# Operand splitting of the sampled weights in a raw-Bass sampled-softmax loss: Activation, Vector and Tensor engine hand-offs over PSUM and SBUF

A Trainium2 kernel in raw Bass, reviewed for correctness before it was run.

## The reference

~~~python
import numpy as np
import jax
import jax.numpy as jnp
def _softmax(x, axis=-1):
    return jax.nn.softmax(x, axis=axis)
def _gelu(x):
    return jax.nn.gelu(x, approximate=True)
def _silu(x):
    return jax.nn.silu(x)
def _sigmoid(x):
    return jax.nn.sigmoid(x)
def _layernorm(x, axis=-1, eps=1e-05):
    m = jnp.mean(x, axis=axis, keepdims=True)
    v = jnp.var(x, axis=axis, keepdims=True)
    return (x - m) / jnp.sqrt(v + eps)
def _scatter_add(tgt, idx, src, axis=0):
    return tgt.at[idx].add(src)
def _segment_sum(src, seg, n):
    return jax.ops.segment_sum(src, seg, n)
kernel_name = 'mk_rec_standalone_d1_rec_r8_748985'
def setup_inputs(seed: int=0):
    np.random.seed(seed)
    _w = jnp.asarray
    def _rec_inputs():
        import jax
        import jax.numpy as jnp
        _rk = jax.random.key(seed)
        r_movie_id = jax.random.randint(jax.random.fold_in(_rk, 1), (2048, 1), 145, 999883, jnp.int32)
        r_target_movie_id = jax.random.randint(jax.random.fold_in(_rk, 2), (2048, 1), 238, 999973, jnp.int32)
        return (r_movie_id, r_target_movie_id)
    r_movie_id, r_target_movie_id = _rec_inputs()
    def _L0_rec_setup():
        import jax, jax.numpy as jnp
        import numpy as np
        VOCAB = 125000
        EMBED = 64
        BATCH = 1024
        NUM_SAMPLED = 1024
        NEG_INF = -1000000000.0
        def _log_uniform_expected_count(ids, num_sampled, range_max):
            idsf = ids.astype(jnp.float32)
            p = (jnp.log(idsf + 2.0) - jnp.log(idsf + 1.0)) / jnp.log(float(range_max) + 1.0)
            return -jnp.expm1(num_sampled * jnp.log1p(-p))
        key = jax.random.key(seed)
        k1, k2, k3, k4, k5, k6 = jax.random.split(key, 6)
        movie_id = jax.random.randint(k1, (BATCH, 1), 0, VOCAB, dtype=jnp.int32)
        target_movie_id = jax.random.randint(k2, (BATCH, 1), 0, VOCAB, dtype=jnp.int32)
        sampled_ids = jax.random.randint(k3, (NUM_SAMPLED,), 0, VOCAB, dtype=jnp.int32)
        front_emb = jax.random.normal(k4, (VOCAB, EMBED), dtype=jnp.float32) * 0.05
        after_emb = jax.random.normal(k5, (VOCAB, EMBED), dtype=jnp.float32) * 0.05
        after_bias = jax.random.normal(k6, (VOCAB,), dtype=jnp.float32) * 0.05
        return {'movie_id': movie_id, 'target_movie_id': target_movie_id, 'sampled_ids': sampled_ids, 'front_emb': front_emb, 'after_emb': after_emb, 'after_bias': after_bias}
    _L0_rec_all = _L0_rec_setup()
    _L0_rec_in = {k: v for k, v in _L0_rec_all.items() if k in ('sampled_ids', 'front_emb', 'after_emb', 'after_bias')}
    del _L0_rec_all
    return {'r_movie_id': r_movie_id, 'r_target_movie_id': r_target_movie_id, 'L0_rec_sampled_ids': _L0_rec_in['sampled_ids'], 'L0_rec_front_emb': _L0_rec_in['front_emb'], 'L0_rec_after_emb': _L0_rec_in['after_emb'], 'L0_rec_after_bias': _L0_rec_in['after_bias']}
def reference(r_movie_id, r_target_movie_id, L0_rec_sampled_ids, L0_rec_front_emb, L0_rec_after_emb, L0_rec_after_bias):
    import jax
    import jax.numpy as jnp
    def _L0_rec_ref(movie_id, target_movie_id, sampled_ids, front_emb, after_emb, after_bias):
        import jax, jax.numpy as jnp
        import numpy as np
        VOCAB = 125000
        EMBED = 64
        BATCH = 1024
        NUM_SAMPLED = 1024
        NEG_INF = -1000000000.0
        def _log_uniform_expected_count(ids, num_sampled, range_max):
            idsf = ids.astype(jnp.float32)
            p = (jnp.log(idsf + 2.0) - jnp.log(idsf + 1.0)) / jnp.log(float(range_max) + 1.0)
            return -jnp.expm1(num_sampled * jnp.log1p(-p))
        inputs = front_emb[movie_id[:, 0]]
        labels = target_movie_id[:, 0]
        true_w = after_emb[labels]
        true_b = after_bias[labels]
        samp_w = after_emb[sampled_ids]
        samp_b = after_bias[sampled_ids]
        true_logits = jnp.sum(inputs * true_w, axis=-1) + true_b
        sampled_logits = jnp.einsum('bd,sd->bs', inputs, samp_w) + samp_b
        true_logits = true_logits - jnp.log(_log_uniform_expected_count(labels, NUM_SAMPLED, VOCAB))
        sampled_logits = sampled_logits - jnp.log(_log_uniform_expected_count(sampled_ids, NUM_SAMPLED, VOCAB))[None, :]
        hits = sampled_ids[None, :] == labels[:, None]
        sampled_logits = jnp.where(hits, sampled_logits + NEG_INF, sampled_logits)
        logits = jnp.concatenate([true_logits[:, None], sampled_logits], axis=1)
        loss = jax.nn.logsumexp(logits, axis=1) - logits[:, 0]
        return loss
    y = _L0_rec_ref(r_movie_id, r_target_movie_id, L0_rec_sampled_ids, L0_rec_front_emb, L0_rec_after_emb, L0_rec_after_bias)
    return y
_drawn_inputs = setup_inputs
def setup_inputs(seed=0):
    import zlib
    import numpy as np
    out = dict(_drawn_inputs(seed))
    spreads = {}
    factors = {'L0_rec_front_emb': 8.0, 'L0_rec_after_emb': 8.0, 'L0_rec_after_bias': 7.005}
    for name, (base, spread) in spreads.items():
        noise = np.random.default_rng([zlib.crc32(name.encode()), seed]).standard_normal(out[name].shape)
        drawn = base * np.exp(spread * noise) if base else spread * noise
        out[name] = jnp.asarray(drawn.astype(out[name].dtype))
    for name, factor in factors.items():
        out[name] = (out[name] * factor).astype(out[name].dtype)
    return out
~~~

## The kernel before

This version failed with a data race:

~~~text
PsumBankConflict: PSUM bank conflict (core 0): DVE READ(psum) and the earlier Activation READ(psum) both use PSUM bank 1, partitions 0-31, and nothing orders them: the earlier instruction is Activation instruction #9 and engine DVE is only synchronized with Activation instructions through #8. Two engines may not access one 2048-byte PSUM bank within the same 32-partition quadrant at the same time, reads included and whether or not their bytes overlap (here partitions 0-63 on Activation and 0-63 on DVE): the bank is one single-ported RAM per partition and the hardware does not arbitrate. On trn2 the NEFF runs to completion and NRT reports TRAINIUM_NC_ERROR_TYPE_PSUM_COLLISION (NRT_EXEC_COMPLETED_WITH_ERR, code 1004), a colliding read can return corrupted data and a colliding Activation or DVE write is mostly dropped; measured for every pairing of a PE write, an Activation read or write and a DVE read or write in one block, clean across quadrants and across banks. Order the two with a semaphore wait, or put them on different banks. (neuron-cc's scheduler fences such pairs, in a pass concourse does not run; Tile serializes the accesses to each PSUM bank.)
Prior Instruction I-403 : ACT TensorCopy out=[dt.float32r@wT_high_set+65792:[[1024, 64], [1, 256]]] in=[dt.float32@psum_set+512:[[4096, 64], [1, 256]]]  update:S[wT_high_ok]++1
[cut]
~~~

~~~python
import math
import numpy as np
import concourse.bass as bass
from concourse import mybir
from concourse.alu_op_type import AluOpType as ALU
from contextlib import ExitStack
P = 128
VOCAB = 125000
EMBED = 64
AUG = EMBED + 1
SAMPLES = 1024
BATCH = 2048
SAMPLE_TILES = SAMPLES // P
TILES = BATCH // P
NEG_INF = -1e9
BANK = 512
SLOTS = 3
QUARTERS = 4
CORR = SAMPLE_TILES + TILES
SPREAD = P * (CORR + TILES)
X_GROUPS = [(0, 1), (1, 2)] + [(t, t + 2) for t in range(2, TILES, 2)]
ACT_MASKS = (0, 1, 2, 3, 6, 9, 12, 15)
DOT = 4
SQRT_HALF = 0.70710677
LOG_P = (0.070376836, -0.1151461, 0.116769984)
LOG_Q = (-0.12420141, 0.14249323, -0.16668057)
LOG_R = (0.20000714, -0.24999994, 0.3333333)
LN2_LOW, LN2_HIGH = -0.00021219444, 0.6933594
def log_uniform_loss(nc, ids, sample_row, front, after, out):
    f32, f32r, i32 = mybir.dt.float32, mybir.dt.float32r, mybir.dt.int32
    ACT = mybir.ActivationFunctionType
    ctx = ExitStack()
    with ctx:
        def sb(name, shape, dt=f32):
            return ctx.enter_context(nc.sbuf_tensor(name, shape, dt))
        def sem(name):
            return ctx.enter_context(nc.semaphore(name))
        LAB = SAMPLE_TILES
        MOV = SAMPLE_TILES + TILES
        COLS = MOV + TILES
        id_cols = sb("id_cols", [P, COLS], i32)
        limits = sb("limits", [P, COLS], i32)
        wrap = sb("wrap", [P, COLS])
        wrapped = sb("wrapped", [P, COLS])
        rows = sb("rows", [P, COLS], i32)
        label = sb("label", [P, TILES])
        neg_label = sb("neg_label", [P, TILES])
        sample_ids = sb("sample_ids", [P, SAMPLES], i32)
        ident = sb("ident", [P, P])
        ln_big = sb("ln_big", [P, 1])
        w_rows = sb("w_rows", [P, SAMPLE_TILES, AUG])
        x_rows = sb("x_rows", [P, TILES, AUG])
        t_rows = sb("t_rows", [P, TILES, AUG])
        wT_high = sb("wT_high", [P, SAMPLES], f32r)
        wT_low = sb("wT_low", [P, SAMPLES], f32r)
        xT = sb("xT", [P, BATCH], f32r)
        b_cols = sb("b_cols", [P, SAMPLE_TILES])
        b_split = sb("b_split", [P, SAMPLE_TILES, 2], f32r)
        b_parts = sb("b_parts", [P, SAMPLES], f32r)
        ones = sb("ones", [P, P], f32r)
        masks = sb("masks", [P, TILES, SAMPLES])
        prod = sb("prod", [P, TILES, AUG])
        arg = sb("arg", [P, 2 * CORR])
        expo_i = sb("expo_i", [P, 2 * CORR], i32)
        mant_i = sb("mant_i", [P, 2 * CORR], i32)
        small = sb("small", [P, 2 * CORR])
        expo = sb("expo", [P, 2 * CORR])
        mant_small = sb("mant_small", [P, 2 * CORR])
        r = sb("r", [P, 2 * CORR])
        r2 = sb("r2", [P, 2 * CORR])
        r3 = sb("r3", [P, 2 * CORR])
        poly = sb("poly", [P, 2 * CORR])
        poly_q = sb("poly_q", [P, 2 * CORR])
        poly_r = sb("poly_r", [P, 2 * CORR])
        half = sb("half", [P, 2 * CORR])
        logs = sb("logs", [P, 2 * CORR])
        diff = sb("diff", [P, CORR])
        tries = sb("tries", [P, CORR])
        series = sb("series", [P, CORR])
        exp_tries = sb("exp_tries", [P, CORR])
        is_small = sb("is_small", [P, CORR], i32)
        count = sb("count", [P, CORR])
        below = sb("below", [P, CORR])
        log_count = sb("log_count", [P, CORR])
        lowest = sb("lowest", [P, TILES])
        sums = sb("sums", [P, TILES])
        log_sums = sb("log_sums", [P, TILES])
        base = sb("base", [P, TILES])
        dots = sb("dots", [P, TILES])
        gap = sb("gap", [P, TILES])
        neg_gap = sb("neg_gap", [P, TILES])
        ratio = sb("ratio", [P, TILES])
        rest = sb("rest", [P, TILES])
        loss = sb("loss", [P, TILES])
        psum = ctx.enter_context(nc.psum_tensor("psum", [P, 8, BANK], f32))
        def logits(t):
            return psum[:, 2 * (t % SLOTS):2 * (t % SLOTS) + 2, :].rearrange("p a n -> p (a n)")
        def x_bank(g):
            return 2 * SLOTS + g % 2
        def x_arrived(g):
            a, b = X_GROUPS[g]
            return 16 * (b - a)
        def x_cols(g):
            a, b = X_GROUPS[g]
            return slice(a * P, b * P)
        def group_of(t):
            return t if t < 2 else t // 2 + 1
        def w_cols(q):
            return slice(2 * q * P, (2 * q + 2) * P)
        ids_in = sem("ids_in")
        row_in = sem("row_in")
        limits_ok = sem("limits_ok")
        rows_ok = sem("rows_ok")
        pool_consts_ok = sem("pool_consts_ok")
        dve_consts_ok = sem("dve_consts_ok")
        ident_zero = sem("ident_zero")
        ident_ok = sem("ident_ok")
        labels_ok = sem("labels_ok")
        w_in = [sem(f"w_in{q}") for q in range(QUARTERS)]
        x_in = [sem(f"x_in{g}") for g in range(len(X_GROUPS))]
        t_in = [sem(f"t_in{k}") for k in range(TILES // DOT)]
        step = sem("step")
        tries_ok = sem("tries_ok")
        exp_tries_ok = sem("exp_tries_ok")
        count_ok = sem("count_ok")
        log_count_ok = sem("log_count_ok")
        w_turned = sem("w_turned")
        wT_high_ok = sem("wT_high_ok")
        wT_low_ok = sem("wT_low_ok")
        b_split_ok = sem("b_split_ok")
        b_turned = sem("b_turned")
        b_low_ok = sem("b_low_ok")
        b_high_ok = sem("b_high_ok")
        x_turned = sem("x_turned")
        x_high_ok = sem("x_high_ok")
        xT_ok = sem("xT_ok")
        logits_ok = sem("logits_ok")
        act_square = sem("act_square")
        act_mask = sem("act_mask")
        dve_mask = sem("dve_mask")
        lowest_ok = sem("lowest_ok")
        exp_ok = sem("exp_ok")
        log_sums_ok = sem("log_sums_ok")
        prod_ok = sem("prod_ok")
        neg_gap_ok = sem("neg_gap_ok")
        ratio_ok = sem("ratio_ok")
        rest_ok = sem("rest_ok")
        loss_ok = sem("loss_ok")
        out_ok = sem("out_ok")
        DVE_MASKS = [t for t in range(TILES) if t not in ACT_MASKS]
        block = ctx.enter_context(nc.Block())
        @block.sync
        def _(sp):
            sp.dma_start(id_cols[:, :], ids).then_inc(ids_in, 16)
            sp.dma_start(sample_ids[:, :], sample_row.rearrange("(a n) -> a n", a=1).to_broadcast([P, SAMPLES])
                         ).then_inc(row_in, 16)
            sp.wait_ge(loss_ok, 1)
            sp.dma_start(out.rearrange("(p t) -> p t", t=TILES), loss[:, :]).then_inc(out_ok, 16)
            sp.wait_ge(out_ok, 16)
        @block.gpsimd
        def _(pool):
            pool.iota(limits[:, :], pattern=[[P, COLS]], base=VOCAB - 1, channel_multiplier=1).then_inc(limits_ok, 1)
            pool.memset(ident[:, :], 0.0).then_inc(ident_zero, 1)
            pool.memset(x_rows[:, :, EMBED], 1.0).then_inc(pool_consts_ok, 1)
            pool.wait_ge(ident_zero, 1)
            pool.affine_select(out=ident[:, :], in_=ident[:, :], compare_op=ALU.not_equal, fill=1.0,
                               base=0, pattern=[[-1, P]], channel_multiplier=1).then_inc(ident_ok, 1)
            def gather(dst, table, col):
                return pool.indirect_dma_start(dst, None, table,
                                               bass.IndirectOffsetOnAxis(ap=rows[:, col:col + 1], axis=0))
            pool.wait_ge(rows_ok, 1)
            for j in range(SAMPLE_TILES):
                gather(w_rows[:, j, :], after, j).then_inc(w_in[j // 2], 16)
            for g in range(len(X_GROUPS)):
                for t in range(*X_GROUPS[g]):
                    gather(x_rows[:, t, 0:EMBED], front, MOV + t).then_inc(x_in[g], 16)
            for t in range(TILES):
                gather(t_rows[:, t, :], after, LAB + t).then_inc(t_in[t // DOT], 16)
        @block.tensor
        def _(pe):
            pe.wait_ge(ident_ok, 1)
            pe.wait_ge(dve_consts_ok, 1)
            def turn_w(q):
                pe.wait_ge(w_in[q], 32)
                for i in range(2):
                    m = nc.tensor.transpose(psum[0:EMBED, q, i * P:(i + 1) * P], w_rows[:, 2 * q + i, 0:EMBED],
                                            ident[:, :])
                m.then_inc(w_turned, 1)
            def turn_b(q):
                pe.wait_ge(b_split_ok, q + 1)
                for i in range(2):
                    j = 2 * (q % 2) + i
                    m = nc.tensor.transpose(psum[0:2, 4 + q // 2, j * P:(j + 1) * P],
                                            b_split[:, 2 * q + i, :].bitcast(f32), ident[:, :])
                m.then_inc(b_turned, 1)
            def turn_x(g):
                pe.wait_ge(x_in[g], x_arrived(g))
                if g >= 2:
                    pe.wait_ge(xT_ok, g - 1)
                for i, t in enumerate(range(*X_GROUPS[g])):
                    m = nc.tensor.transpose(psum[0:EMBED, x_bank(g), i * P:(i + 1) * P], x_rows[:, t, 0:EMBED],
                                            ident[:, :])
                m.then_inc(x_turned, 1)
            def keep_busy(n):
                for _ in range(n):
                    nc.tensor.matmul(psum[:, 7, :], ones[:, :], ones[:, 0:1].to_broadcast([P, BANK]),
                                     start=True, stop=True)
            def score(t):
                if t >= SLOTS:
                    pe.wait_ge(exp_ok, t - SLOTS + 1)
                x = xT[:, t * P:(t + 1) * P]
                for h in range(2):
                    if t == 0:
                        pe.wait_ge(wT_low_ok, 2 * h + 2)
                        pe.wait_ge((b_low_ok, b_high_ok)[h], 1)
                    part = slice(h * BANK, (h + 1) * BANK)
                    o = psum[:, 2 * (t % SLOTS) + h, :]
                    nc.tensor.matmul(o, x, wT_high[:, part], start=True, stop=False)
                    nc.tensor.matmul(o, x, wT_low[:, part], start=False, stop=False)
                    m = nc.tensor.matmul(o, ones[:, :], b_parts[:, part], start=False, stop=True)
                m.then_inc(logits_ok, 1)
            turn_w(0)
            keep_busy(2)
            turn_w(1)
            keep_busy(4)
            turn_w(2)
            turn_b(0)
            turn_b(1)
            keep_busy(3)
            turn_w(3)
            turn_b(2)
            turn_b(3)
            turn_x(0)
            for t in range(TILES):
                if t % 2 == 0 and 2 <= t < TILES - 2:
                    turn_x(group_of(t + 2))
                pe.wait_ge(xT_ok, group_of(t) + 1)
                score(t)
                if t == 0:
                    turn_x(1)
                    turn_x(group_of(2))
        @block.scalar
        def _(act):
            nc.scalar.preload_act_table_set("natural_log_exp_and_others")
            def square(t):
                nc.scalar.activation(masks[:, t, :], sample_ids[:, :], ACT.Square,
                                     bias=neg_label[:, t:t + 1], scale=1.0).then_inc(act_square, 1)
            def hit(t):
                act.wait_ge(act_square, ACT_MASKS.index(t) + 1)
                nc.scalar.activation(masks[:, t, :], masks[:, t, :], ACT.Exp, bias=ln_big[:, 0:1],
                                     scale=-256.0).then_inc(act_mask, 1)
            def raise_w(q):
                act.wait_ge(w_turned, q + 1)
                nc.scalar.copy(wT_high[0:EMBED, w_cols(q)], psum[0:EMBED, q, 0:2 * P]).then_inc(wT_high_ok, 1)
                nc.scalar.copy(wT_high[EMBED:, w_cols(q)], psum[0:EMBED, q, 0:2 * P]).then_inc(wT_high_ok, 1)
            def raise_x(g):
                act.wait_ge(x_turned, g + 1)
                n = x_cols(g).stop - x_cols(g).start
                nc.scalar.mul(xT[0:EMBED, x_cols(g)], psum[0:EMBED, x_bank(g), 0:n], -1.0).then_inc(x_high_ok, 1)
            def exps(t):
                act.wait_ge(lowest_ok, t + 1)
                nc.scalar.activation(logits(t), logits(t), ACT.Exp, bias=lowest[:, t:t + 1], scale=-1.0,
                                     accum_out=sums[:, t:t + 1]).then_inc(exp_ok, 1)
            act.wait_ge(row_in, 16)
            act.wait_ge(labels_ok, 1)
            square(0)
            hit(0)
            square(1)
            raise_w(0)
            hit(1)
            act.wait_ge(tries_ok, 1)
            nc.scalar.activation(exp_tries[:, :], tries[:, :], ACT.Exp, scale=-1.0).then_inc(exp_tries_ok, 1)
            raise_w(1)
            act.wait_ge(count_ok, 1)
            nc.scalar.activation(log_count[:, :], count[:, :], ACT.Ln).then_inc(log_count_ok, 1)
            square(2)
            raise_w(2)
            act.wait_ge(b_turned, 2)
            nc.scalar.copy(b_parts[0:2, 0:BANK], psum[0:2, 4, :]).then_inc(b_low_ok, 1)
            hit(2)
            raise_w(3)
            raise_x(0)
            raise_x(1)
            raise_x(2)
            square(3)
            hit(3)
            between = {0: (square, 6), 1: (hit, 6), 3: (square, 9), 4: (hit, 9), 6: (square, 12), 7: (hit, 12),
                       9: (square, 15), 10: (hit, 15)}
            for t in range(TILES):
                exps(t)
                if t % 2 == 0 and t + 4 < TILES:
                    raise_x(group_of(t + 4))
                if t in between:
                    make, u = between[t]
                    make(u)
            act.wait_ge(exp_ok, TILES)
            nc.scalar.activation(log_sums[:, :], sums[:, :], ACT.Ln).then_inc(log_sums_ok, 1)
            act.wait_ge(neg_gap_ok, 1)
            nc.scalar.activation(ratio[:, :], neg_gap[:, :], ACT.Exp).then_inc(ratio_ok, 1)
            act.wait_ge(ratio_ok, 1)
            nc.scalar.activation(rest[:, :], ratio[:, :], ACT.Ln, bias=1.0).then_inc(rest_ok, 1)
        @block.vector
        def _(dve):
            V = nc.vector
            linked = [0]
            def link(ins):
                linked[0] += 1
                ins.then_inc(step, 1)
                dve.wait_ge(step, linked[0])
            def make_mask(t):
                V.tensor_scalar(masks[:, t, :], sample_ids[:, :], label[:, t:t + 1], -NEG_INF, ALU.is_equal,
                                ALU.mult).then_inc(dve_mask, 1)
            def lower_w(q):
                for i, half_rows in enumerate((slice(0, EMBED), slice(EMBED, P))):
                    dve.wait_ge(wT_high_ok, 2 * q + i + 1)
                    m = V.tensor_tensor(wT_low[half_rows, w_cols(q)], psum[0:EMBED, q, 0:2 * P],
                                        wT_high[half_rows, w_cols(q)].bitcast(f32), ALU.subtract)
                m.then_inc(wT_low_ok, 1)
            def split_b(q):
                dve.wait_ge(w_in[q], 32)
                pair = slice(2 * q, 2 * q + 2)
                link(V.tensor_tensor(b_cols[:, pair], log_count[:, pair], w_rows[:, pair, EMBED], ALU.subtract))
                link(V.tensor_copy(b_split[:, pair, 0], b_cols[:, pair]))
                V.tensor_tensor(b_split[:, pair, 1], b_cols[:, pair], b_split[:, pair, 0].bitcast(f32),
                                ALU.subtract).then_inc(b_split_ok, 1)
            def lower_x(g):
                dve.wait_ge(x_high_ok, g + 1)
                n = x_cols(g).stop - x_cols(g).start
                V.scalar_tensor_tensor(xT[EMBED:, x_cols(g)], psum[0:EMBED, x_bank(g), 0:n], -1.0,
                                       xT[0:EMBED, x_cols(g)].bitcast(f32), ALU.mult, ALU.subtract).then_inc(xT_ok, 1)
            V.memset(b_parts[:, :].bitcast(f32), 0.0)
            V.memset(ones[:, :].bitcast(f32), 1.0).then_inc(dve_consts_ok, 1)
            V.memset(ln_big[:, :], math.log(-NEG_INF))
            dve.wait_ge(limits_ok, 1)
            dve.wait_ge(ids_in, 16)
            V.tensor_scalar(wrap[:, :], id_cols[:, :], 0.0, float(VOCAB), ALU.is_lt, ALU.mult)
            link(V.scalar_tensor_tensor(wrapped[:, :], id_cols[:, :], float(-VOCAB), limits[:, :], ALU.max, ALU.min))
            V.tensor_tensor(rows[:, :], wrapped[:, :], wrap[:, :], ALU.add).then_inc(rows_ok, 1)
            V.tensor_scalar(label[:, :], id_cols[:, LAB:MOV], 1.0, None, ALU.mult)
            V.tensor_scalar(neg_label[:, :], id_cols[:, LAB:MOV], -1.0, None, ALU.mult).then_inc(labels_ok, 1)
            V.tensor_scalar(below[:, :], id_cols[:, 0:CORR], 0.0, 3e38, ALU.min, ALU.mult)
            V.tensor_scalar(arg[:, 0:CORR], id_cols[:, 0:CORR], 1.0, None, ALU.add)
            link(V.tensor_scalar(arg[:, CORR:], id_cols[:, 0:CORR], 2.0, None, ALU.add))
            bits = arg[:, :].bitcast(i32)
            V.tensor_scalar(expo_i[:, :], bits, 23, None, ALU.logical_shift_right)
            link(V.tensor_scalar(mant_i[:, :], bits, 0x7fffff, 0x3f000000, ALU.bitwise_and, ALU.bitwise_or))
            m = mant_i[:, :].bitcast(f32)
            V.tensor_scalar(small[:, :], m, SQRT_HALF, None, ALU.is_lt)
            link(V.scalar_tensor_tensor(mant_small[:, :], m, SQRT_HALF, m, ALU.is_lt, ALU.mult))
            V.scalar_tensor_tensor(expo[:, :], expo_i[:, :], 126.0, small[:, :], ALU.subtract, ALU.subtract)
            link(V.scalar_tensor_tensor(r[:, :], m, 1.0, mant_small[:, :], ALU.subtract, ALU.add))
            V.tensor_scalar(poly[:, :], r[:, :], LOG_P[0], LOG_P[1], ALU.mult, ALU.add)
            V.tensor_scalar(poly_q[:, :], r[:, :], LOG_Q[0], LOG_Q[1], ALU.mult, ALU.add)
            V.tensor_scalar(poly_r[:, :], r[:, :], LOG_R[0], LOG_R[1], ALU.mult, ALU.add)
            link(V.tensor_tensor(r2[:, :], r[:, :], r[:, :], ALU.mult))
            V.tensor_tensor(poly[:, :], poly[:, :], r[:, :], ALU.mult)
            V.tensor_tensor(poly_q[:, :], poly_q[:, :], r[:, :], ALU.mult)
            V.tensor_tensor(poly_r[:, :], poly_r[:, :], r[:, :], ALU.mult)
            V.scalar_tensor_tensor(half[:, :], r2[:, :], -0.5, r[:, :], ALU.mult, ALU.add)
            link(V.tensor_tensor(r3[:, :], r2[:, :], r[:, :], ALU.mult))
            link(V.scalar_tensor_tensor(poly[:, :], poly[:, :], LOG_P[2], r3[:, :], ALU.add, ALU.mult))
            link(V.scalar_tensor_tensor(poly[:, :], poly_q[:, :], LOG_Q[2], poly[:, :], ALU.add, ALU.add))
            link(V.tensor_tensor(poly[:, :], poly[:, :], r3[:, :], ALU.mult))
            link(V.scalar_tensor_tensor(poly[:, :], poly_r[:, :], LOG_R[2], poly[:, :], ALU.add, ALU.add))
            link(V.tensor_tensor(poly[:, :], poly[:, :], r3[:, :], ALU.mult))
            link(V.scalar_tensor_tensor(poly[:, :], expo[:, :], LN2_LOW, poly[:, :], ALU.mult, ALU.add))
            link(V.tensor_tensor(half[:, :], half[:, :], poly[:, :], ALU.add))
            link(V.scalar_tensor_tensor(logs[:, :], expo[:, :], LN2_HIGH, half[:, :], ALU.mult, ALU.add))
            link(V.tensor_tensor(diff[:, :], logs[:, CORR:], logs[:, 0:CORR], ALU.subtract))
            log_range = math.log(VOCAB + 1.0)
            c = [SAMPLES / (n * log_range ** n) for n in range(1, 6)]
            link(V.tensor_scalar(tries[:, :], diff[:, :], c[4], c[3], ALU.mult, ALU.add))
            link(V.tensor_tensor(tries[:, :], tries[:, :], diff[:, :], ALU.mult))
            for n in (2, 1, 0):
                link(V.scalar_tensor_tensor(tries[:, :], tries[:, :], c[n], diff[:, :], ALU.add, ALU.mult))
            e = [(-1.0) ** n / math.factorial(n + 1) for n in range(7)]
            V.tensor_scalar(is_small[:, :], tries[:, :], 0.5, None, ALU.is_lt).then_inc(tries_ok, 1)
            link(V.tensor_scalar(series[:, :], tries[:, :], e[6], e[5], ALU.mult, ALU.add))
            link(V.tensor_tensor(series[:, :], series[:, :], tries[:, :], ALU.mult))
            for n in (4, 3, 2, 1, 0):
                link(V.scalar_tensor_tensor(series[:, :], series[:, :], e[n], tries[:, :], ALU.add, ALU.mult))
            dve.wait_ge(exp_tries_ok, 1)
            link(V.tensor_scalar(count[:, :], exp_tries[:, :], -1.0, 1.0, ALU.mult, ALU.add))
            link(V.copy_predicated(count[:, :], is_small[:, :], series[:, :]))
            V.tensor_tensor(count[:, :], count[:, :], below[:, :], ALU.add).then_inc(count_ok, 1)
            lower_w(0)
            lower_w(1)
            dve.wait_ge(log_count_ok, 1)
            split_b(0)
            split_b(1)
            dve.wait_ge(row_in, 16)
            make_mask(DVE_MASKS[0])
            lower_w(2)
            split_b(2)
            make_mask(DVE_MASKS[1])
            split_b(3)
            dve.wait_ge(b_turned, QUARTERS)
            V.tensor_copy(b_parts[0:2, BANK:], psum[0:2, 5, :]).then_inc(b_high_ok, 1)
            lower_w(3)
            lower_x(0)
            lower_x(1)
            def mask_and_reduce(t):
                dve.wait_ge(logits_ok, t + 1)
                if t in ACT_MASKS:
                    dve.wait_ge(act_mask, ACT_MASKS.index(t) + 1)
                else:
                    dve.wait_ge(dve_mask, DVE_MASKS.index(t) + 1)
                V.tensor_tensor_reduce(out=logits(t), in0=logits(t), in1=masks[:, t, :],
                                       scale=1.0, scalar=3e38, op0=ALU.add, op1=ALU.min,
                                       accum_out=lowest[:, t:t + 1]).then_inc(lowest_ok, 1)
            def dot(k):
                tiles = slice(DOT * k, DOT * (k + 1))
                dve.wait_ge(x_in[group_of(DOT * k + DOT - 1)], x_arrived(group_of(DOT * k + DOT - 1)))
                dve.wait_ge(x_in[group_of(DOT * k + 1)], x_arrived(group_of(DOT * k + 1)))
                dve.wait_ge(x_in[group_of(DOT * k)], x_arrived(group_of(DOT * k)))
                dve.wait_ge(t_in[k], 16 * DOT)
                V.tensor_tensor(prod[:, tiles, :], x_rows[:, tiles, :], t_rows[:, tiles, :],
                                ALU.mult).then_inc(prod_ok, 1)
                dve.wait_ge(prod_ok, k + 1)
                V.tensor_reduce(dots[:, tiles], prod[:, tiles, :], mybir.AxisListType.X, ALU.add)
            masks_made = 2
            dve.wait_ge(pool_consts_ok, 1)
            for t in range(TILES):
                mask_and_reduce(t)
                if t == 0:
                    lower_x(group_of(2))
                if t % 2 and t + 3 < TILES:
                    lower_x(group_of(t + 3))
                if masks_made < len(DVE_MASKS) and t % 3 != 2:
                    make_mask(DVE_MASKS[masks_made])
                    masks_made += 1
                if t in (11, 13, 15):
                    dot((t - 11) // 2)
            dve.wait_ge(log_sums_ok, 1)
            link(V.tensor_tensor(base[:, :], log_sums[:, :], lowest[:, :], ALU.subtract))
            link(V.tensor_tensor(base[:, :], base[:, :], log_count[:, SAMPLE_TILES:], ALU.add))
            dot(3)
            link(V.tensor_tensor(gap[:, :], base[:, :], dots[:, :], ALU.subtract))
            V.scalar_tensor_tensor(neg_gap[:, :], gap[:, :], -1.0, gap[:, :], ALU.mult, ALU.min
                                   ).then_inc(neg_gap_ok, 1)
            dve.wait_ge(rest_ok, 1)
            V.scalar_tensor_tensor(loss[:, :], gap[:, :], 0.0, rest[:, :], ALU.max, ALU.add).then_inc(loss_ok, 1)
def kernel(**inputs):
    import concourse.bacc as bacc
    from concourse.bass_utils import run_bass_kernel_spmd as run
    nc = bacc.Bacc("TRN2", target_bir_lowering=False, num_devices=1)
    got = {k: np.asarray(v) for k, v in inputs.items()}
    sampled = got["L0_rec_sampled_ids"]
    arrays = {
        "ids": np.concatenate([sampled.reshape(SAMPLE_TILES, P).T, got["r_target_movie_id"].reshape(P, TILES),
                               got["r_movie_id"].reshape(P, TILES)], axis=1),
        "sample_row": sampled,
        "front": got["L0_rec_front_emb"],
        "after": np.concatenate([got["L0_rec_after_emb"], got["L0_rec_after_bias"].reshape(VOCAB, 1)], axis=1),
    }
    for k in ("front", "after"):
        arrays[k] = np.concatenate([arrays[k], np.repeat(arrays[k][-1:], SPREAD, axis=0)])
    arrays = {k: np.ascontiguousarray(a) for k, a in arrays.items()}
    args = [nc.dram_tensor(k, a.shape, mybir.dt.from_np(a.dtype), kind="ExternalInput").ap()
            for k, a in arrays.items()]
    out = nc.dram_tensor("out", (BATCH,), mybir.dt.float32, kind="ExternalOutput").ap()
    log_uniform_loss(nc, *args, out)
    return run(nc, [arrays], core_ids=[0]).results[0]["out"]
~~~

## The change

The change removes the overlap of Activation and Vector reads on the PSUM bank that holds a transposed weight quarter. Activation now reads the bank once, rounds it into the lower half of `wT_high`, and fills the upper half by an SBUF copy after waiting for its own first copy. Vector takes the rounded lower half as the subtrahend for both halves of `wT_low`, so it needs only the first copy. Because `wT_low_ok` no longer implies that the upper half of `wT_high` is written, the Tensor engine waits on `wT_high_ok` itself before the first scores.

~~~diff
--- before.py
+++ after.py
@@ -210,8 +210,9 @@
                     pe.wait_ge(exp_ok, t - SLOTS + 1)
                 x = xT[:, t * P:(t + 1) * P]
                 for h in range(2):
                     if t == 0:
+                        pe.wait_ge(wT_high_ok, 4 * h + 4)
                         pe.wait_ge(wT_low_ok, 2 * h + 2)
                         pe.wait_ge((b_low_ok, b_high_ok)[h], 1)
                     part = slice(h * BANK, (h + 1) * BANK)
                     o = psum[:, 2 * (t % SLOTS) + h, :]
@@ -251,9 +252,11 @@
                                      scale=-256.0).then_inc(act_mask, 1)
             def raise_w(q):
                 act.wait_ge(w_turned, q + 1)
                 nc.scalar.copy(wT_high[0:EMBED, w_cols(q)], psum[0:EMBED, q, 0:2 * P]).then_inc(wT_high_ok, 1)
-                nc.scalar.copy(wT_high[EMBED:, w_cols(q)], psum[0:EMBED, q, 0:2 * P]).then_inc(wT_high_ok, 1)
+                act.wait_ge(wT_high_ok, 2 * q + 1)
+                nc.scalar.copy(wT_high[EMBED:, w_cols(q)], wT_high[0:EMBED, w_cols(q)].bitcast(f32)
+                               ).then_inc(wT_high_ok, 1)
             def raise_x(g):
                 act.wait_ge(x_turned, g + 1)
                 n = x_cols(g).stop - x_cols(g).start
                 nc.scalar.mul(xT[0:EMBED, x_cols(g)], psum[0:EMBED, x_bank(g), 0:n], -1.0).then_inc(x_high_ok, 1)
@@ -310,12 +313,12 @@
             def make_mask(t):
                 V.tensor_scalar(masks[:, t, :], sample_ids[:, :], label[:, t:t + 1], -NEG_INF, ALU.is_equal,
                                 ALU.mult).then_inc(dve_mask, 1)
             def lower_w(q):
-                for i, half_rows in enumerate((slice(0, EMBED), slice(EMBED, P))):
-                    dve.wait_ge(wT_high_ok, 2 * q + i + 1)
+                dve.wait_ge(wT_high_ok, 2 * q + 1)
+                for half_rows in (slice(0, EMBED), slice(EMBED, P)):
                     m = V.tensor_tensor(wT_low[half_rows, w_cols(q)], psum[0:EMBED, q, 0:2 * P],
-                                        wT_high[half_rows, w_cols(q)].bitcast(f32), ALU.subtract)
+                                        wT_high[0:EMBED, w_cols(q)].bitcast(f32), ALU.subtract)
                 m.then_inc(wT_low_ok, 1)
             def split_b(q):
                 dve.wait_ge(w_in[q], 32)
                 pair = slice(2 * q, 2 * q + 2)
~~~

## The check

The check is the build for the chip, then a run in the instruction-level simulator with its race detector on. The run must end, and the outputs must be finite and agree with the reference within bounds. The ways it can end:

A. it passes
B. a data race: two accesses to the same memory (SBUF, PSUM or DRAM) that nothing orders, a PSUM bank conflict among them
C. a semaphore race: a wait that different increments can meet, or an increment or clear that is not ordered with a wait and can change what the wait sees
D. deadlock or hang: instructions wait on each other for ever, whether the build finds the cycle, the simulator stops, or the run times out
E. NaN or inf turns up in an output or on the way
F. wrong values: finite, but they differ from the reference by more than the check allows
G. a read of memory that was never written or still holds another tile's data, or an access out of bounds
H. the build refuses the kernel: no space, an operand or instruction that the hardware rules do not allow, or a check of the builder such as low-precision accumulation
I. the chip stops the program with an error

## The review, before the run

**Changed area**

- **Banks 0–3, weight turn.** PE writes bank q, and Activation reads it after `act.wait_ge(w_turned, q + 1)`. Vector reads it after `dve.wait_ge(wT_high_ok, 2 * q + 1)`. Activation's second copy now reads SBUF, so the reported bank conflict is gone.
- **Activation on itself.** The second copy reads what the first wrote. `act.wait_ge(wT_high_ok, 2 * q + 1)` orders them.
- **`wT_high_ok` counts.** There are two increments per quarter, eight in all, only from Activation. PE waits for 4 (quarters 0 and 1) and 8 (quarters 2 and 3), which match the two 512-column parts.
- **Values.** Rounding an already rounded f32r value changes nothing. Both halves of `wT_low` get the same residue as before.
- **Reuse by `score`.** `wT_low_ok` at 2 and then 4 frees banks 0–3. `b_low_ok` and `b_high_ok` free banks 4 and 5 before `score(2)`.

**Code after the old stop, not yet shown clean**

- **Logits ring.** PE, Vector, Activation and PE again are chained by `logits_ok`, `lowest_ok` and `exp_ok >= t - SLOTS + 1`. Safe.
- **Banks 6 and 7.** There are nine groups. PE, Activation and Vector all handle them in order 0 to 8. `turn_x(g)` waits for `xT_ok >= g - 1`, so the earlier user of the bank has been read. `keep_busy` writes bank 7 only before `turn_x(1)`, on the same engine.
- **Deadlock.** `raise_x(k+2)` follows `exps(2k-2)` and needs `turn_x(k+2)`, issued at PE trip 2k. Apart from the gathers' `x_in`, that trip needs only earlier `exp_ok` and `xT_ok` values. No cycle was found.
- **Masks.** Eight come from Activation and eight from Vector. Each is made before its reduce and waited for by index.
- **Gathers.** `limits` reaches VOCAB-1+5119, and the tables have VOCAB+5120 rows. In bounds.
- **Uninitialised reads.** The fourth-bank columns of the bias turn, the ones column of `x_rows` and the other rows of `b_parts` are all written before use.
- **Numerics.** The sign convention, the hit offset and the softplus form agree with the reference.

**Same-engine hazards on Vector**

The kernel treats a Vector result as unsafe for the next Vector instruction until a semaphore has been waited for. `link` does this in the log chain, `prod_ok` between product and reduction, and `dve_mask` before a mask is used. The Trainium skill's VectorE page supports this: the pipeline drain does not make a same-engine read after write safe, and stale tails were measured.

One pair lacks the wait. `dot` ends with `V.tensor_reduce(dots[:, tiles], prod[:, tiles, :], mybir.AxisListType.X, ALU.add)`, which has no increment. For k = 0, 1 and 2, later waits cover it; the `base` links come after `dot(2)`.

The tail then runs `dot(3)` followed by `link(V.tensor_tensor(gap[:, :], base[:, :], dots[:, :], ALU.subtract))`. `link` puts its wait after the instruction it receives, so it does not order `gap` behind the reduction.

The last Vector wait before `gap` is `prod_ok >= 4`, which covers the product but not the reduction. `gap` reads all 16 columns, while columns 12–15 were written by the instruction directly before it. No instruction stands between them.

In the simulator the values may still come out right. A detector that tracks which instructions an engine has been synchronized with should report Vector reading `dots` against its own earlier write. The old stop hid this, because it came at `lower_w(1)`, far earlier.

**Least trust:** the `dot(3)` to `gap` hand-over. The remaining doubt is whether the detector counts program order on one engine as order. The self-waits throughout the kernel, including the one this change adds, argue that it does not.

A 0.22, B 0.70, C 0.01, D 0.02, E 0.01, F 0.02, G 0.01, H 0.01, I 0.00

Forecast: B

## The result

The version failed with a data race.

~~~text
RaceCondition: Single-core race (core 0)
READ(dots) without proper synchronization with prior op WRITE(dots) which is DVE instruction #131, but this READ is only synchronized with DVE instructions through #130.
Prior Instruction I-727 : DVE TensorReduce wait:S[prod_ok]>=4 out=[dt.float32@dots_set+12:[[16, 128], [1, 4]]] in=[dt.float32@prod_set+780:[[1040, 128], [65, 4], [1, 65]]] op=AluOpType.add axis=AxisListType.X 
Current Instruction I-728 : DVE TensorTensor out=[dt.float32@gap_set:[[16, 128], [1, 16]]] in=[dt.float32@base_set:[[16, 128], [1, 16]], dt.float32@dots_set:[[16, 128], [1, 16]]] op=AluOpType.subtract  update:S[step]++1
~~~

## The repair

A later version passed the same check. Against the failing version:

~~~diff
--- before.py
+++ after.py
@@ -20,7 +20,7 @@
 SPREAD = P * (CORR + TILES)
 X_GROUPS = [(0, 1), (1, 2)] + [(t, t + 2) for t in range(2, TILES, 2)]
 ACT_MASKS = (0, 1, 2, 3, 6, 9, 12, 15)
-DOT = 4
+T_GROUPS = [(0, 4), (4, 8), (8, 12), (12, 13), (13, 14), (14, 15), (15, 16)]
 SQRT_HALF = 0.70710677
 LOG_P = (0.070376836, -0.1151461, 0.116769984)
 LOG_Q = (-0.12420141, 0.14249323, -0.16668057)
@@ -118,7 +118,7 @@
         labels_ok = sem("labels_ok")
         w_in = [sem(f"w_in{q}") for q in range(QUARTERS)]
         x_in = [sem(f"x_in{g}") for g in range(len(X_GROUPS))]
-        t_in = [sem(f"t_in{k}") for k in range(TILES // DOT)]
+        t_in = [sem(f"t_in{k}") for k in range(len(T_GROUPS))]
         step = sem("step")
         tries_ok = sem("tries_ok")
         exp_tries_ok = sem("exp_tries_ok")
@@ -142,6 +142,7 @@
         exp_ok = sem("exp_ok")
         log_sums_ok = sem("log_sums_ok")
         prod_ok = sem("prod_ok")
+        dot_ok = sem("dot_ok")
         neg_gap_ok = sem("neg_gap_ok")
         ratio_ok = sem("ratio_ok")
         rest_ok = sem("rest_ok")
@@ -174,8 +175,9 @@
             for g in range(len(X_GROUPS)):
                 for t in range(*X_GROUPS[g]):
                     gather(x_rows[:, t, 0:EMBED], front, MOV + t).then_inc(x_in[g], 16)
-            for t in range(TILES):
-                gather(t_rows[:, t, :], after, LAB + t).then_inc(t_in[t // DOT], 16)
+            for k, (a, b) in enumerate(T_GROUPS):
+                for t in range(a, b):
+                    gather(t_rows[:, t, :], after, LAB + t).then_inc(t_in[k], 16)
         @block.tensor
         def _(pe):
             pe.wait_ge(ident_ok, 1)
@@ -412,15 +414,18 @@
                                        scale=1.0, scalar=3e38, op0=ALU.add, op1=ALU.min,
                                        accum_out=lowest[:, t:t + 1]).then_inc(lowest_ok, 1)
             def dot(k):
-                tiles = slice(DOT * k, DOT * (k + 1))
-                dve.wait_ge(x_in[group_of(DOT * k + DOT - 1)], x_arrived(group_of(DOT * k + DOT - 1)))
-                dve.wait_ge(x_in[group_of(DOT * k + 1)], x_arrived(group_of(DOT * k + 1)))
-                dve.wait_ge(x_in[group_of(DOT * k)], x_arrived(group_of(DOT * k)))
-                dve.wait_ge(t_in[k], 16 * DOT)
-                V.tensor_tensor(prod[:, tiles, :], x_rows[:, tiles, :], t_rows[:, tiles, :],
-                                ALU.mult).then_inc(prod_ok, 1)
+                a, b = T_GROUPS[k]
+                for g in range(group_of(a), group_of(b - 1) + 1):
+                    dve.wait_ge(x_in[g], x_arrived(g))
+                dve.wait_ge(t_in[k], 16 * (b - a))
+                if b - a == 1:
+                    V.tensor_tensor_reduce(out=prod[:, a, :], in0=x_rows[:, a, :], in1=t_rows[:, a, :],
+                                           scale=1.0, scalar=0.0, op0=ALU.mult, op1=ALU.add,
+                                           accum_out=dots[:, a:b]).then_inc(dot_ok, 1)
+                    return
+                V.tensor_tensor(prod[:, a:b, :], x_rows[:, a:b, :], t_rows[:, a:b, :], ALU.mult).then_inc(prod_ok, 1)
                 dve.wait_ge(prod_ok, k + 1)
-                V.tensor_reduce(dots[:, tiles], prod[:, tiles, :], mybir.AxisListType.X, ALU.add)
+                V.tensor_reduce(dots[:, a:b], prod[:, a:b, :], mybir.AxisListType.X, ALU.add).then_inc(dot_ok, 1)
             masks_made = 2
             dve.wait_ge(pool_consts_ok, 1)
             for t in range(TILES):
@@ -432,12 +437,14 @@
                 if masks_made < len(DVE_MASKS) and t % 3 != 2:
                     make_mask(DVE_MASKS[masks_made])
                     masks_made += 1
-                if t in (11, 13, 15):
-                    dot((t - 11) // 2)
+                if t in (10, 12, 14):
+                    dot((t - 10) // 2)
             dve.wait_ge(log_sums_ok, 1)
             link(V.tensor_tensor(base[:, :], log_sums[:, :], lowest[:, :], ALU.subtract))
             link(V.tensor_tensor(base[:, :], base[:, :], log_count[:, SAMPLE_TILES:], ALU.add))
-            dot(3)
+            for k in range(3, len(T_GROUPS)):
+                dot(k)
+            dve.wait_ge(dot_ok, len(T_GROUPS))
             link(V.tensor_tensor(gap[:, :], base[:, :], dots[:, :], ALU.subtract))
             V.scalar_tensor_tensor(neg_gap[:, :], gap[:, :], -1.0, gap[:, :], ALU.mult, ALU.min
                                    ).then_inc(neg_gap_ok, 1)
~~~

## Which parts matter

Each of these was run through the same check:

- only the part of the repair at lines 145 to 145 (from `neg_gap_ok = sem("neg_gap_ok")`) of the failing version: failed with a data race, as before
- the repair without its part at lines 435 to 440 (from `if t in (11, 13, 15):`) of the failing version: failed with a data race, as before

## Why

The faulty lines stand in the Vector block and the change did not touch them. `dot(k)` ends with `V.tensor_reduce(dots[:, tiles], prod[:, tiles, :], mybir.AxisListType.X, ALU.add)`, which increments no semaphore. The tail then calls `dot(3)` and directly after it `link(V.tensor_tensor(gap[:, :], base[:, :], dots[:, :], ALU.subtract))`.

For k = 3, `tiles` is columns 12 to 15 of `dots`. The message names that write: `dots_set+12:[[16, 128], [1, 4]]`, with `wait:S[prod_ok]>=4`. It is DVE instruction #131. The next instruction, I-728, reads all sixteen columns of `dots`.

The last thing Vector waited for before I-728 is `dve.wait_ge(prod_ok, k + 1)`, here 4. That increment comes from the product in front of the reduction, so Vector is synchronized through #130 only. `link` does not help, because it calls `dve.wait_ge(step, linked[0])` after the instruction it is given. It orders what follows `gap`, not what precedes it.

The reductions of k = 0, 1 and 2 end the same way but are covered. The two `base` links and the `prod_ok` wait of `dot(3)` lie between them and the read.

The same pair was in the version before. That one stopped earlier, on the PSUM bank shared by Activation and Vector. The change let the run go far enough to meet this pair, and the new message says nothing of PSUM.

In the repair, three pieces work together:

- the declaration `dot_ok = sem("dot_ok")`;
- `.then_inc(dot_ok, 1)` on the reductions;
- `dve.wait_ge(dot_ok, len(T_GROUPS))` before `gap`.

There are seven groups. Three increments come from `V.tensor_reduce` and four from `V.tensor_tensor_reduce`, so the wait for 7 is met only when every write of `dots` has completed. This is a real wait on completion, so it cures the fault and does not merely silence the check.

The runs of parts agree. The declaration alone failed with a data race as before. The repair without lines 435 to 440, which hold the trip change, the loop over the later groups and the wait, also failed with a data race. That part is therefore needed. Inside it no run separates the wait from the loop or from the trips moved to `(10, 12, 14)`.

By reading, the wait is what orders the pair. Splitting the last group into single tiles, the fused `V.tensor_tensor_reduce`, the per-group `t_in` counts and the earlier trips do not order `gap` behind a write of `dots`. No run tested them apart.

A smaller repair would keep `DOT = 4` and write `link(V.tensor_reduce(dots[:, tiles], prod[:, tiles, :], mybir.AxisListType.X, ALU.add))` inside `dot`. The `step` wait would then stand between the reduction and `gap` (not run).

The evidence does not settle whether the simulated values were wrong, since the detector stopped the run.

## On a chip

Probably harmful: `gap` could take stale values in columns 12 to 15 of `dots`, giving a wrong loss for those tiles. This rests on the Trainium skill's page "VectorE: DVE Perf Modes", which reports stale reads measured on trn2 between consecutive Vector instructions with no semaphore, a `tensor_reduce` result among them. This exact pair, where the result is read as a tensor operand, was not run on a chip.

## The review in hindsight

The review was right in letter and in place. The deciding step was to ask, for each Vector result read by the next Vector instruction, which wait covers the producer. It wrote that "`link` puts its wait after the instruction it receives, so it does not order `gap` behind the reduction", and that `prod_ok >= 4` "covers the product but not the reduction". The tool's #130 and #131 are exactly those two instructions, and its columns 12 to 15 are those the review named.

It also went past the changed lines to code that the earlier stop had kept the run from reaching. It left open "whether the detector counts program order on one engine as order". The result settles that it does not for a Vector read of what the Vector instruction before it wrote. Its remark that the values may still come out right in the simulator remains unshown.

## What to carry to other kernels

In raw Bass, an instruction that reads what the instruction before it on the same Vector engine wrote needs a semaphore wait on that write or an explicit drain between the two; program order is not enough for the race detector, and stale reads were measured on trn2. With a helper that waits after the instruction it wraps, check the instruction in front of each wrapped one too, above all where a function ends in an instruction without an increment. When a change removes the first reported race, review the code after the old stop as if it had never been checked.
